# A change to a kernel

A Trainium2 kernel in raw Bass. Each change is traced through the code before it is run; then its result is given, and at the end why.

## The inputs

From the reference program:

~~~python
kernel_name = 'mk_flamingo_gated_d2_seqx_r8_b06e83'
~~~

The reference program's inputs, by name, type and shape:

~~~text
x: float32 [8, 256, 128]
ctx_1024: float32 [8, 512, 128]
g_xattn: float32 [2]
g_ffn: float32 [2]
L0_xattn_Wq: float32 [128, 128]
L0_xattn_bq: float32 [128]
L0_xattn_Wk: float32 [128, 128]
L0_xattn_bk: float32 [128]
L0_xattn_Wv: float32 [128, 128]
L0_xattn_bv: float32 [128]
L0_xattn_Wo: float32 [128, 128]
L0_xattn_bo: float32 [128]
L0_ffn_gate_w: float32 [8, 128]
L0_ffn_gate_b: float32 [8]
L0_ffn_w1: float32 [8, 512, 128]
L0_ffn_b1: float32 [8, 512]
L0_ffn_w2: float32 [8, 128, 512]
L0_ffn_b2: float32 [8, 128]
L1_xattn_sa_wq: float32 [128, 128]
L1_xattn_sa_bq: float32 [128]
L1_xattn_sa_wk: float32 [128, 128]
L1_xattn_sa_bk: float32 [128]
L1_xattn_sa_wv: float32 [128, 128]
L1_xattn_sa_bv: float32 [128]
L1_xattn_ln1_g: float32 [128]
L1_xattn_ln1_b: float32 [128]
L1_xattn_ca_wq: float32 [128, 128]
L1_xattn_ca_bq: float32 [128]
L1_xattn_ca_wk: float32 [128, 128]
L1_xattn_ca_bk: float32 [128]
L1_xattn_ca_wv: float32 [128, 128]
L1_xattn_ca_bv: float32 [128]
L1_xattn_ln2_g: float32 [128]
L1_xattn_ln2_b: float32 [128]
L1_xattn_fc1_w: float32 [128, 512]
L1_xattn_fc1_b: float32 [512]
L1_xattn_fc2_w: float32 [512, 128]
L1_xattn_fc2_b: float32 [128]
L1_xattn_ln3_g: float32 [128]
L1_xattn_ln3_b: float32 [128]
L1_ffn_g1: float32 [128]
L1_ffn_g2: float32 [128]
L1_ffn_wq: float32 [128, 128]
L1_ffn_wk: float32 [128, 32]
L1_ffn_wv: float32 [128, 32]
L1_ffn_wo: float32 [128, 128]
L1_ffn_gate: float32 [128, 4]
L1_ffn_w1: float32 [4, 128, 384]
L1_ffn_w2: float32 [4, 384, 128]
L1_ffn_w3: float32 [4, 128, 384]
~~~

## The kernel

This version passes the check below. Parts that the changes do not touch are left out, as marked.

~~~python
from contextlib import ExitStack
import numpy as np
import concourse.bass as bass
import concourse.mybir as mybir
from concourse.alu_op_type import AluOpType as ALU
F32 = mybir.dt.float32
BF16 = mybir.dt.bfloat16
ACT = mybir.ActivationFunctionType
AX = mybir.AxisListType
P = 128
D = 128
B = 8
SQ = 256
QT = SQ // P
SC = 512
HEADS = 16
HD = D // HEADS
PARTS = 3
# ... lines 19 to 21 left out
GH = 4
NG = HEADS // GH
VW = 32
SCALE = float(HD) ** -0.5
RING = 8
TWO_ONES = float(np.array(0x3F803F80, np.uint32).view(np.float32))
BIG = -1.0e30
E0, H0 = 8, 512
HALF = B // 2
GT = HALF * QT
# ... lines 32 to 38 stand in the diff
BLK = 512
NBLK = B * SQ // BLK
BT = BLK // P
EPS = 1e-5
EPS_RMS = 1.1920928955078125e-07
class Att:
# ... lines 45 to 47 left out
        self.slots = HEADS * self.kt * SQ // 1024
        self.hps = HEADS // self.slots
        self.gs = self.slots // NG
        self.lead = 2 * self.gs + 1
        self.avs = self.kt // 2
    def units(self, s):
        return 1 if self.rope and s % self.gs else 2
# ... lines 55 to 61 left out
RUNS = [(0, N)]
def att(n):
    return ATTS[n // B]
# ... lines 65 to 77 stand in the diff
        it[11] = [("proj", n, None)]
        it[14] = [("apply", n, None)]
    else:
        it[8] = [("resid", n, None)]
        it[12] = [("apply", n, None)]
    return it
def s_units(n, s, u):
    out = [("S", n, (s, u))]
    a = att(n)
    gs = a.gs
    if u == a.units(s) - 1 and s % gs == gs - 1:
        out.append(("maxsplit", n, s // gs))
    return out
def s_plan(lo, hi):
    plan = {(n, s): [] for n in range(lo, hi) for s in range(att(n).slots)}
    plan[None] = []
# ... lines 94 to 111 left out
def ffn_items():
    it = {}
    def put(n, p, *steps):
        it.setdefault((n, p), []).extend(steps)
# ... lines 116 to 136 left out
    for i in range(NBLK - 1):
        n = 3 * B + 2 * i + 3
        put(n, 3, ("m1.gload", i, None))
        put(n, 8, ("m1.gate", i, None))
        for k in range(5):
            put(n, 9 + k, ("m1.choose", i, k))
    return it
def moe0_items():
    it = {}
    def put(n, p, *steps):
        it.setdefault((n + p // 16, p % 16), []).extend(steps)
    for b in range(B):
        if b % HALF < HALF - 1:
            for p, kind in ((3, "m0.gate"), (6, "m0.choose"), (9, "m0.rank")):
                put(b + 2, p, (kind, b, None))
# ... lines 152 to 189 stand in the diff
WEIGHTS_AT = B + HALF - 1
def body(n, plan):
    a = att(n)
    lo, hi = run_of(n)
    items = {p: [] for p in range(16)}
    def put(p, *steps):
        items[p] += list(steps)
# ... lines 197 to 220 left out
        for p, st in post_items(n - 1).items():
# ... lines 222 to 230 left out
    for k in range(2):
        if 0 <= 2 * (n - WEIGHTS_AT) + k < 2 + 3 * E1:
            put((6, 12)[k], ("weights", n, 2 * (n - WEIGHTS_AT) + k))
    for p in range(16):
        put(p, *MOE0_ITEMS.get((n, p), ()))
        put(p, *FFN_ITEMS.get((n, p), ()))
# ... lines 237 to 258 stand in the diff
    if att(n).kt > 2:
        steps.append(("ksplit", n, 1))
    return steps
def start_steps(plan):
    out = [("loadx", 0, None), ("loadin", 0, None), ("loadx", 1, None), ("loadin", 1, None)]
# ... lines 264 to 273 left out
def moe1_steps():
    n = N - 1
    post = [st for p, sts in sorted(post_items(n).items()) for st in sts]
    lag = 3
# ... lines 278 to 282 left out
        def put(k, *steps):
            extra.setdefault(k, []).extend(steps)
# ... lines 285 to 312 left out
def all_steps():
    out = []
    for lo, hi in RUNS:
        plan = s_plan(lo, hi)
# ... lines 317 to 321 left out
def count(kinds, last=lambda st: True):
    at = {}
    for st in STEPS:
        if st[0] in kinds and last(st):
            at[st] = len(at)
    return at
MISC = count(MISC_KINDS)
SLOT = count(E_KINDS)
UNIT = count(("S",))
# ... lines 331 to 340 left out
    for st, c in RING_AT.items():
# ... lines 342 to 349 left out
RING_AT = count(("E", "f.h", "m1.h"))
# ... lines 351 to 357 left out
def program(nc, dram, outs):
    es = ExitStack()
    with es:
        def sb(name, shape, dt=F32):
            return es.enter_context(nc.sbuf_tensor(name, shape, dt))
        def sem(name):
            return es.enter_context(nc.semaphore(name))
# ... lines 365 to 378 left out
        NEXT = {"att1": "att2", "att2": "ffn", "att3": "moe1"}
# ... lines 380 to 383 left out
        e_ps = es.enter_context(nc.psum_tensor("e_ps", [P, 2, 1024], F32))
        s_ps = es.enter_context(nc.psum_tensor("s_ps", [P, 2, 512], F32))
        av_ps = es.enter_context(nc.psum_tensor("av_ps", [P, 512], F32))
        misc = es.enter_context(nc.psum_tensor("misc", [P, 512], F32))
# ... lines 388 to 402 left out
        ropes = sb("ropes", [P, 4, SQ])
        maskb = sb("maskb", [P, 2, P], BF16)
        nhalf = sb("nhalf", [P, BT])
# ... lines 406 to 412 stand in the diff
        w3_1 = wbig[:, E1 * H1:2 * E1 * H1].rearrange("p (e h) -> p e h", e=E1)
        w2_1 = wbig[:, 2 * E1 * H1:3 * E1 * H1].rearrange("p (e t d) -> p e t d", e=E1, t=H1 // P)
        fc1 = wbig[:, 3 * E1 * H1:3 * E1 * H1 + HF]
        fc2 = wbig[:, 3 * E1 * H1 + HF:3 * E1 * H1 + 2 * HF].rearrange("p (t d) -> p t d", t=HF // P)
# ... lines 417 to 445 left out
        aT = sb("aT", [P, SQ])
# ... lines 447 to 449 left out
        nT = sb("nT", [P, SQ])
        tmp = sb("tmp", [P, 512])
        mask_f = tmp[:, 0:2 * P].rearrange("p (a b) -> p a b", a=2)
        def norm_set(name, t):
            return {"stats": sb(f"{name}_stats", [P, t, 6]), "mv": sb(f"{name}_mv", [P, t, 2]),
                    "rin": sb(f"{name}_rin", [P, t]), "rstd": sb(f"{name}_rstd", [P, t])}
        LX, LA, LF = norm_set("lx", QT), norm_set("la", QT), norm_set("lf", BT)
        FB = sb("FB", [P, 6, BLK])
        OT4 = OT[:, :, :, :].rearrange("p a g c -> p (a g c)").rearrange("p (n c) -> p n c", n=4)
        def as_rows(buf):
# ... lines 460 to 466 stand in the diff
        f_x, f_res, f_res2, f_out = FB[:, 0, :], as_rows(FB[:, 1, :]), as_rows(FB[:, 4, :]), as_rows(FB[:, 5, :])
        m1_g = [FB[:, 5, :], FB[:, 3, :]]
        m1_x = [FB[:, 0, :], OT4[:, 0, :]]
        m1_res = [as_rows(FB[:, 1, :]), as_rows(OT4[:, 1, :])]
# ... lines 471 to 481 left out
        m0_hid = sb("m0_hid", [P, 2, H0 // P * TILE])
# ... lines 483 to 485 left out
        rank = sb("rank", [P, GT])
# ... lines 487 to 510 left out
        x_rstd = sem("x_rstd")
# ... lines 512 to 520 left out
        s_drained = sem("s_drained")
# ... lines 522 to 525 left out
        misc_filled = sem("misc_filled")
        misc_drained = sem("misc_drained")
        q_ready = sem("q_ready")
        k_ready = sem("k_ready")
        q_split = sem("q_split")
        k_split = sem("k_split")
        max_split = sem("max_split")
        stats_ready = sem("stats_ready")
        rstd_ready = sem("rstd_ready")
        norm_ready = sem("norm_ready")
        f_stats = sem("f_stats")
        f_rstd = sem("f_rstd")
        x_stored = [sem("x_stored0"), sem("x_stored1")]
# ... lines 539 to 544 stand in the diff
        m0_win = [sem(f"m0_win{k}") for k in range(WRING)]
        m0_xin = [sem("m0_xin0"), sem("m0_xin1")]
        m0_ystored = [sem("m0_ystored0"), sem("m0_ystored1")]
# ... lines 548 to 561 left out
        m1_stored = [sem("m1_stored0"), sem("m1_stored1")]
        FIRST = 16 * 6
        VECS = 16
# ... lines 565 to 570 stand in the diff
            return g * len(range(k % WRING, NT, WRING)) + k // WRING
        def f_stat(i, s):
            return 3 * i + s + 1
        block = es.enter_context(nc.Block())
        @block.sync
        def _(sp):
            def first(dst, src):
                sp.dma_start(dst, src).then_inc(first_loaded, 16)
            def late(dst, src):
                sp.dma_start(dst, src).then_inc(late_loaded, 16)
            def step(kind, n, arg):
                if kind in ("loadx", "loadin", "qstore", "kstore", "loadqk", "maxT", "loadres", "nT", "weights", "xstore"):
                    att_step(kind, n, arg)
                elif kind == "m0.xload":
                    if arg == 0:
                        sp.wait_ge(m0_sent, 16 * GT * (n + 1))
                    if m0_tile(n, arg):
                        prev = (n, arg - 2) if arg >= 2 else (n - 1, NT - 1 if (NT - 1) % 2 == arg else NT - 2)
# ... lines 589 to 596 stand in the diff
                    for m in (2 * B + 2 * n, 2 * B + 2 * n + 1):
                        sp.wait_ge(out_stored[m % 2], out_count(m))
# ... lines 599 to 604 left out
                elif kind == "f.store":
                    if arg == 0:
                        sp.wait_ge(f_stats, f_stat(n, 1))
                        sp.dma_start(block_rows("x3", n), f_res2).then_inc(f_stored, 16)
                    elif arg == 1:
# ... lines 610 to 616 stand in the diff
                        sp.wait_ge(out_stored[m % 2], out_count(m))
                    if n < 2:
                        sp.wait_ge(f_stored, 48 * NBLK)
                    else:
                        sp.wait_ge(misc_filled, MISC[("m1.gate", n - 2, None)] + 1)
                    sp.dma_start(m1_g[n % 2], feat["moe1"][:, n * BLK:(n + 1) * BLK]).then_inc(m1_gin[n % 2], 16)
                elif kind == "m1.load":
# ... lines 624 to 628 left out
                    elif n == 1:
                        sp.wait_ge(misc_filled, MISC[("ctx", N - 1, 1)] + 1)
# ... lines 631 to 636 left out
            def att_step(kind, n, arg):
                a, par, b = att(n), n % 2, n % B
                if kind == "weights":
                    if arg == 0:
                        sp.wait_ge(misc_filled, MISC[("m0.down", B // HALF - 1, NT - 1)] + 1)
# ... lines 642 to 644 left out
                    else:
                        k = arg - 2
                        dst, src = ((w1_1, "w1_1"), (w3_1, "w3_1"), (w2_1, "w2_1"))[k // E1]
                        sp.dma_start(dst[:, k % E1], dram[src][:, k % E1]).then_inc(w1_loaded, 16)
# ... lines 649 to 672 left out
                elif kind == "qstore":
                    sp.wait_ge(q_split, n + 1)
# ... lines 675 to 677 left out
                    dst = q_scr[par].rearrange("(t r) p c -> p t r c", r=PARTS)
                    for t in range(PARTS):
                        src = qp[:, t, :].unsqueeze(1).to_broadcast([P, PARTS, SQ])
                        sp.dma_start(dst[:, t, :, :], src).then_inc(q_stored[par], 16)
                elif kind == "kstore":
                    sp.wait_ge(k_split, n + 1)
                    dst = k_parts(par, a.keys).rearrange("(r t) p c -> p r t c", r=PARTS)
                    for r in range(PARTS):
                        sp.dma_start(dst[:, r, :, :], kp[:, :, 0:a.keys]).then_inc(k_stored[par], 16)
                elif kind == "loadqk":
# ... lines 688 to 696 left out
                    sp.wait_ge(k_stored[par], 48 * (n // 2 + 1))
                    k_src = k_parts(par, a.keys).rearrange("t (d h) c -> (t d) h c", h=HEADS)
# ... lines 699 to 705 stand in the diff
                    if a.name == "att1":
# ... lines 707 to 713 stand in the diff
                    sp.dma_start(batch_rows(RES[a.name][1], b), own[:, par, :, :]).then_inc(out_stored[par], 16)
                    if a.name in NEXT:
                        dst = feat[NEXT[a.name]].rearrange("p (b c) -> b p c", c=SQ)
                        sp.dma_start(dst[b], nT[:, :]).then_inc(out_stored[par], 16)
# ... lines 718 to 739 left out
            for g in range(B // HALF):
                blank = dram["blank"].unsqueeze(0).to_broadcast([NT, TILE, D])
                sp.dma_start(xs_rows[g].rearrange("(n r) d -> n r d", r=TILE), blank).then_inc(blank_stored, 16)
            for st in STEPS[4:]:
                step(*st)
            sp.wait_ge(m1_stored[0], 16 * NBLK // 2)
# ... lines 746 to 817 stand in the diff
                    po.indirect_dma_start(out=xs_rows[n], out_offset=index, in_=zg[:, arg, :], in_offset=None) \
# ... lines 819 to 825 stand in the diff
                    for t in range(QT):
                        j = QT * (n % HALF) + t
                        index = bass.IndirectOffsetOnAxis(ap=ypos[:, g, j:j + 1], axis=0)
# ... lines 829 to 835 stand in the diff
                step(*st)
        @block.scalar
        def _(act):
# ... lines 839 to 848 left out
            def step(kind, n, arg):
                st = (kind, n, arg)
                if kind == "E":
# ... lines 852 to 854 left out
                    dst, src = prob[:, RING_AT[st] % RING, :], e_ps[:, c % 2, :]
                    if a.rope:
                        dst = dst.rearrange("p (h c) -> p h c", h=a.hps)[:, :, 0:SQ + P]
                        src = src.rearrange("p (h c) -> p h c", h=a.hps)[:, :, 0:SQ + P]
                    act.activation(dst, src, ACT.Exp).then_inc(e_drained, 1)
# ... lines 860 to 862 left out
                elif kind == "xT":
                    act.wait_ge(misc_filled, MISC[st] + 1)
                    act.activation(inT[:, n % 2, :], misc[:, 0:SQ], ACT.Copy).then_inc(misc_drained, 1)
                elif kind == "q" and not att(n).rope:
# ... lines 867 to 874 left out
                    act.sem_inc(misc_drained, 1)
                elif kind == "k" and not att(n).rope:
# ... lines 877 to 885 left out
                    act.sem_inc(misc_drained, 1)
                elif kind == "maxT":
# ... lines 888 to 891 left out
                    act.activation(mrow[:, arg % 2, :], misc[0:PARTS * GH, :].bitcast(BF16)[:, 0:SQ], ACT.Copy) \
                        .then_inc(misc_drained, 1)
                elif kind == "aT":
                    act.wait_ge(misc_filled, MISC[st] + 1)
                    act.activation(aT[:, :], misc[:, 0:SQ], ACT.Copy).then_inc(misc_drained, 1)
                elif kind == "nT":
                    act.wait_ge(misc_filled, MISC[st] + 1)
                    if 0 < n <= B:
                        act.wait_ge(misc_filled, MISC[("m0.gate", n - 1, None)] + 1)
                    elif n:
                        act.wait_ge(out_stored[1 - n % 2], out_count(n - 1))
                    act.activation(nT[:, :], misc[:, 0:SQ], ACT.Copy).then_inc(misc_drained, 1)
# ... lines 904 to 906 left out
                elif kind == "m0.xT":
# ... lines 908 to 910 left out
                    act.activation(xs_T[:, arg % 2, :], misc[:, 0:TILE], ACT.Copy).then_inc(misc_drained, 1)
                elif kind == "m0.h":
                    c = SLOT[st]
                    act.wait_ge(e_filled, c + 1)
                    if arg >= 2:
                        act.wait_ge(misc_filled, MISC[("m0.down", n, arg - 2)] + 1)
                    for t in range(H0 // P):
                        b1 = w_0[:, arg % WRING, 2 * H0 + t:2 * H0 + t + 1]
# ... lines 919 to 930 stand in the diff
                    prob_free(st)
                    for u in range(2):
# ... lines 933 to 940 left out
                elif kind == "f.nT":
# ... lines 942 to 944 left out
                    act.activation(fT, misc[:, :], ACT.Copy).then_inc(misc_drained, 1)
                elif kind == "m1.choose" and arg == 0:
                    act.wait_ge(exp_in, n + 1)
                    act.activation(lg3[:, :, 0:E1], lg2[:, :, 0:E1], ACT.Exp).then_inc(exp_out, 1)
# ... lines 949 to 955 left out
                elif kind == "m1.y":
                    act.wait_ge(av_filled, GROUP[st] + 1)
                    if n:
                        act.wait_ge(misc_filled, MISC[("m1.back", n - 1, None)] + 1)
# ... lines 960 to 963 left out
        def _(ve):
# ... lines 965 to 976 left out
            def apply_norm(L, dst, src, t, rms=False):
                mv, rstd = L["mv"], L["rstd"]
# ... lines 979 to 1012 left out
            def att_step(kind, n, arg):
                st, a, par = (kind, n, arg), att(n), n % 2
                if kind == "S":
# ... lines 1016 to 1024 left out
                    elif a.rope:
                        k = s % a.gs * a.units(0) + u
                        dst = nmax[:, g, 1, 2 * k - 2:2 * k] if k else nmax[:, g, 0, :]
# ... lines 1028 to 1049 left out
                elif kind in ("q", "k") and a.rope:
                    first = 0 if kind == "q" else 2
                    dst, parts, ready = (qf, qp, q_ready) if kind == "q" else (kf, kp, k_ready)
# ... lines 1053 to 1063 left out
                elif kind == "v":
# ... lines 1065 to 1069 left out
                    dst = Vx[:, par, 0:a.kt, :, 0:HD]
# ... lines 1071 to 1087 left out
                elif kind in ("resid", "proj"):
# ... lines 1089 to 1095 left out
                    else:
# ... lines 1097 to 1104 left out
                        else:
                            ve.tensor_tensor(new, src, old, ALU.add).then_inc(misc_drained, 1)
                    stats_of(LA, newres[:, par, :, :], QT).then_inc(stats_ready, 1)
                elif kind == "apply":
                    ve.drain()
                    ve.wait_ge(rstd_ready, n + 1)
                    dst = normed[:, par, :, :]
                    if a.tail == "gate":
                        if n >= HALF:
                            ve.wait_ge(m0_sent, 16 * GT * (n // HALF))
                        j = QT * (n % HALF)
                        apply_norm(LA, zg[:, j:j + QT, :], newres[:, par, :, :], QT).then_inc(norm_ready, 1)
                    else:
# ... lines 1118 to 1121 left out
                        if a.tail == "rms":
                            ve.tensor_tensor(dst, t3, over("att3_g", QT), ALU.mult).then_inc(norm_ready, 1)
                        else:
                            ve.tensor_tensor(t4, t3, over(a.name + "_g", QT), ALU.mult)
                            ve.drain()
                            ve.tensor_tensor(dst, t4, over(a.name + "_b", QT), ALU.add).then_inc(norm_ready, 1)
            def moe0_step(kind, n, arg):
                st, j = (kind, n, arg), QT * (n % HALF)
                if kind == "m0.gate":
# ... lines 1131 to 1135 left out
                    ve.tensor_tensor(lg[:, 0:QT, :], src, gb0[:, :].unsqueeze(1).to_broadcast([P, QT, E0]), ALU.add) \
                        .then_inc(misc_drained, 1)
# ... lines 1138 to 1141 left out
                elif kind == "m0.rank":
# ... lines 1143 to 1148 left out
                    if n % HALF:
                        ve.tensor_tensor(got, src, cum[:, :].unsqueeze(1).to_broadcast(bc), ALU.add)
                        ve.drain()
                        ve.tensor_tensor(cum[:, :], cum[:, :], total, ALU.add).then_inc(misc_drained, 1)
                    else:
                        ve.tensor_copy(got, src)
                        ve.tensor_copy(cum[:, :], total).then_inc(misc_drained, 1)
# ... lines 1156 to 1159 left out
                elif kind == "m0.plan":
# ... lines 1161 to 1184 left out
                    else:
                        w = pl[:, 0:GT * E0].rearrange("p (j e) -> p j e", j=GT)
                        ve.tensor_tensor(w, ohs[:, :, :], te[:, :].unsqueeze(1).to_broadcast([P, GT, E0]), ALU.mult)
                        ve.drain()
                        ve.tensor_reduce(yb[:, :], w, AX.X, ALU.add)
# ... lines 1190 to 1201 stand in the diff
                    ve.wait_ge(f_loaded, 48 * (n + 1))
                    ve.drain()
                    ve.tensor_tensor(f_res, as_rows(misc[:, :]), f_res, ALU.add).then_inc(misc_drained, 1)
                elif kind == "f.stat":
                    stats_of(LF, f_res2 if arg == 1 else f_res, BT).then_inc(f_stats, 1)
                elif kind == "f.norm":
                    ve.wait_ge(f_rstd, f_stat(n, 0))
# ... lines 1209 to 1219 left out
                elif kind == "f.again":
                    ve.wait_ge(f_rstd, f_stat(n, 1))
                    apply_norm(LF, f_res, f_res2, BT)
                elif kind == "f.rms":
                    ve.wait_ge(f_rstd, f_stat(n, 2))
                    apply_norm(LF, f_out, f_res, BT, rms=True)
                elif kind == "f.gain1":
                    ve.drain()
                    ve.tensor_tensor(f_out, f_out, over("g1", BT), ALU.mult).then_inc(f_normed, 1)
            def moe1_step(kind, n, arg):
                st, par = (kind, n, arg), n % 2
                if kind == "m1.gate":
                    ve.wait_ge(misc_filled, MISC[st] + 1)
                    ve.drain()
                    ve.tensor_copy(lg[:, :, 0:E1], misc[:, 0:BT * E1].rearrange("p (t e) -> p t e", e=E1)) \
                        .then_inc(misc_drained, 1)
                elif kind == "m1.choose":
# ... lines 1237 to 1241 left out
                    if arg == 0:
                        ve.tensor_reduce(mx[:, :], l, AX.X, ALU.max)
                        ve.drain()
                        ve.tensor_tensor(l2, l, wide(mx), ALU.subtract).then_inc(exp_in, 1)
# ... lines 1246 to 1259 left out
                    else:
# ... lines 1261 to 1268 left out
                        ve.tensor_tensor(comb[:, n, :, :], l3, wide(mn), ALU.mult).then_inc(m1_chosen, 1)
                elif kind == "m1.spread":
                    ve.wait_ge(misc_filled, MISC[st] + 1)
                    ve.tensor_copy(ohTf[0:E1, :], misc[0:E1, :]).then_inc(misc_drained, 1)
                elif kind == "m1.mask":
# ... lines 1274 to 1276 left out
                    if k >= 0:
                        ve.wait_ge(e_filled, SLOT[("m1.h", k // E1, (k % E1, T1 - 1))] + 1)
                    ve.drain()
                    ve.tensor_tensor(xe[arg % 2], m1_x[par], misc[:, :], ALU.mult).then_inc(misc_drained, 1)
                elif kind == "m1.h":
# ... lines 1282 to 1284 left out
                    ve.tensor_tensor(prob[:, RING_AT[st] % RING, 0:BLK], prob[:, RING_AT[st] % RING, 0:BLK],
                                     prob[:, RING_AT[st] % RING, BLK:2 * BLK], ALU.mult).then_inc(m1_gated, 1)
# ... lines 1287 to 1299 left out
        def _(pe):
# ... lines 1301 to 1313 left out
            def turn(dst, src, tiles):
                for t in range(tiles):
                    last = pe.transpose(dst[:, t * P:t * P + P], src(t), ident[:, :])
                return last
            def att_step(kind, n, arg):
# ... lines 1319 to 1370 left out
                elif kind == "AV":
                    g, t0 = arg
                    if t0 == 0:
                        pe.wait_ge(e_drained, slot(n, (g + 1) * a.gs - 1) + 1)
# ... lines 1375 to 1386 left out
                elif kind == "xT":
                    pe.wait_ge(x_normed, n + 1)
                    turn(misc, lambda t: xn[:, t, :], QT).then_inc(misc_filled, 1)
# ... lines 1390 to 1407 left out
                elif kind == "maxT":
                    pe.wait_ge(max_split, NG * n + arg + 1)
# ... lines 1410 to 1413 left out
                elif kind == "ctx":
                    if arg == 0:
                        pe.wait_ge(av_drained, group(n, NG - 1) + 1)
                    turn(misc, lambda g: OT[:, par, g, arg * P:arg * P + P], NG).then_inc(misc_filled, 1)
                elif kind == "aT":
                    turn(misc, lambda t: att_o[:, t, :], QT).then_inc(misc_filled, 1)
# ... lines 1420 to 1424 left out
                elif kind == "nT":
                    pe.wait_ge(norm_ready, n + 1)
                    src = zg[:, QT * (n % HALF):QT * (n % HALF) + QT, :] if a.tail == "gate" else normed[:, par, :, :]
                    turn(misc, lambda t: src[:, t, :], QT).then_inc(misc_filled, 1)
            def moe0_step(kind, n, arg):
# ... lines 1430 to 1447 left out
                elif kind == "m0.xT":
                    pe.wait_ge(m0_xin[arg % 2], 16 * (m0_tile(n, arg) + 1))
                    turn(misc, lambda t: xs_in[:, arg % 2, t, :], QT).then_inc(misc_filled, 1)
# ... lines 1451 to 1457 stand in the diff
                                         xs_T[:, arg % 2, :], start=True, stop=True)
# ... lines 1459 to 1472 stand in the diff
                    c = SLOT[st]
                    if n == 0:
                        pe.wait_ge(w1_loaded, W1)
# ... lines 1476 to 1490 left out
                elif kind == "f.back":
                    pe.wait_ge(av_drained, GROUP[("f.down", n, None)] + 1)
                    turn(misc, lambda t: ysb[:, t * P:t * P + P], BT).then_inc(misc_filled, 1)
                elif kind == "f.nT":
                    pe.wait_ge(f_normed, n + 1)
                    turn(misc, lambda t: f_out[:, t, :], BT).then_inc(misc_filled, 1)
            def moe1_step(kind, n, arg):
# ... lines 1498 to 1509 left out
                elif kind == "m1.mask":
                    sel = ident[0:E1, arg:arg + 1].to_broadcast([E1, P])
                    pe.matmul(misc[:, :], sel, ohTf[0:E1, :], start=True, stop=True).then_inc(misc_filled, 1)
                elif kind == "m1.h":
                    c, (e, t) = SLOT[st], arg
# ... lines 1515 to 1521 stand in the diff
                              stop=True).then_inc(e_filled, 1)
                elif kind == "m1.down":
                    e, t = arg
# ... lines 1525 to 1535 left out
                elif kind == "m1.back":
                    pe.wait_ge(av_drained, GROUP[("m1.y", n, None)] + 1)
                    turn(misc, lambda t: ysb[:, t * P:t * P + P], BT).then_inc(misc_filled, 1)
            for st in STEPS:
                step(*st)
def kernel(**inputs):
# ... lines 1542 to 1568 left out
    cos, sin = np.repeat(cos, HEADS, axis=0), np.repeat(sin, HEADS, axis=0)
    ropes = np.stack([cos * f32(SCALE), sin * f32(SCALE), cos, sin], axis=1)
    i, k = np.arange(P)[:, None], np.arange(P)[None, :]
    masks = np.stack([np.where(k > i, BIG, 0.0), np.where(i > k, BIG, 0.0)], axis=1)
# ... lines 1573 to 1580 stand in the diff
    host = {
        "x": c(a["x"].reshape(B * SQ, D)),
        "ctxT": c(a["ctx_1024"].transpose(0, 2, 1)),
# ... lines 1584 to 1602 left out
~~~

## The check

Each version is built for the chip and then run in the instruction-level simulator with its race detector on. The run must end, and the outputs must be finite and agree with the reference within bounds. A version can fail by a data race, a semaphore race, a deadlock, NaN or inf, wrong values, a read of memory that it has not written, or a refusal by the build. The simulator fills memory that was never written with NaN and refuses most reads of bytes that still belong to an earlier tile.

## Change 1, to the kernel above

~~~diff
--- before.py
+++ after.py
@@ -32,7 +32,7 @@
 TILE = 256
 NT = HALF * SQ // TILE + E0 - 1
 WRING = 4
-WCOLS = 2 * H0 + 8
+WCOLS = 2 * H0 + H0 // P + D
 E1, H1 = 4, 384
 T1 = H1 // P
 HF = 512
@@ -65,13 +65,13 @@
 def run_of(n):
     return next((lo, hi) for lo, hi in RUNS if lo <= n < hi)
 MISC_KINDS = ("xT", "q", "k", "v", "maxT", "ctx", "aT", "proj", "nT", "f.back", "f.nT", "m0.gate", "m0.rank",
-              "m0.xT", "m0.down", "m0.back", "m1.gate", "m1.spread", "m1.mask", "m1.back")
+              "m0.xT", "m0.down", "m1.gate", "m1.spread", "m1.mask", "m1.back")
 E_KINDS = ("E", "m0.h", "f.h", "m1.h")
 def post_items(n):
     a = att(n)
     if n < B and n % HALF == HALF - 1:
-        return {4: [("ctx", n, 0)], 5: [("ctx", n, 1)], 6: [("aT", n, None)], 8: [("proj", n, None)],
-                10: [("apply", n, None)], 11: [("nT", n, None)]}
+        return {4: [("ctx", n, 0)], 5: [("ctx", n, 1)], 6: [("aT", n, None)], 7: [("proj", n, None)],
+                9: [("apply", n, None)], 10: [("nT", n, None)]}
     it = {6: [("ctx", n, 0)], 7: [("ctx", n, 1)], 15: [("nT", n, None)]}
     if a.wo:
         it[8] = [("aT", n, None)]
@@ -152,38 +152,53 @@
     for g in range(B // HALF):
         last = HALF * g + HALF - 1
         n = last + 1
-        for p, kind in ((12, "m0.gate"), (13, "m0.choose"), (14, "m0.rank")):
+        for p, kind in ((11, "m0.gate"), (12, "m0.choose"), (13, "m0.rank")):
             put(n, p, (kind, last, None))
         for k in range(3):
-            put(n, 15 + k, ("m0.plan", g, k))
-        n += 1
-        put(n, 0, ("m0.wload", g, 0), ("m0.wload", g, 1))
+            put(n, 14 + k, ("m0.plan", g, k))
+        for k in range(WRING):
+            put(n, 16 + k // 2, ("m0.wload", g, k))
         for j in range(GT):
-            put(n, 2 + j // 4, ("m0.scatter", g, j))
-        put(n, 4, ("m0.wload", g, 2), ("m0.wload", g, 3), ("m0.xload", g, 0), ("m0.xload", g, 1))
+            put(n, 17 + j // 2, ("m0.scatter", g, j))
+        p = TILES_AT
+        put(n, p - 2, ("m0.xload", g, 0), ("m0.xload", g, 1))
         for k in range(NT):
-            p = 5 + 4 * k // 3
-            put(n, p, ("m0.xT", g, k))
+            if k + WRING < NT:
+                put(n, p + k + 3, ("m0.wload", g, k + WRING))
             if k + 2 < NT:
-                put(n, p, ("m0.xload", g, k + 2))
-            put(n, p + 1, ("m0.h", g, k))
-            put(n, p + 2, ("m0.down", g, k))
-            if k + WRING < NT:
-                put(n, p + 2, ("m0.wload", g, k + WRING))
-            put(n, p + 3, ("m0.back", g, k))
+                put(n, p + k + 1, ("m0.xload", g, k + 2))
+        p += NT + 3
         m = B + HALF * g
-        put(m - 2, 9, ("loadx", m, None))
-        put(m - 2, 11, ("xstat", m, None), ("loadx", m + 1, None))
-        put(m - 2, 13, ("xapply", m, None), ("xT", m, None))
-        put(m - 2, 14, ("q", m, None), ("qsplit", m, None), ("xstore", m, None))
-        put(m - 2, 15, ("k", m, None), ("ksplit", m, 0), ("xstat", m + 1, None))
-        put(m - 1, 0, ("qstore", m, None))
-        put(m - 1, 2, ("kstore", m, None))
+        put(n, p, ("loadx", m, None))
+        put(n, p + 1, ("loadx", m + 1, None))
+        put(n, p + 2, ("xstat", m, None))
+        put(n, p + 4, ("xapply", m, None))
+        put(n, p + 5, ("xT", m, None), ("xstore", m, None))
+        put(n, p + 6, ("q", m, None), ("qsplit", m, None), ("xstat", m + 1, None))
+        put(n, p + 7, ("k", m, None), ("ksplit", m, 0))
+        put(n, p + 9, ("qstore", m, None))
+        put(n, p + 11, ("kstore", m, None))
+    return it
+def tile_items():
+    it = {}
+    for g in range(B // HALF):
+        n = HALF * g + HALF
+        for p in range(NT + 2):
+            steps = []
+            if 0 <= p - 1 < NT:
+                steps.append(("m0.h", g, p - 1))
+            if 0 <= p - 2 < NT:
+                steps.append(("m0.down", g, p - 2))
+            if p < NT:
+                steps.append(("m0.xT", g, p))
+            it[(n + (TILES_AT + p) // 16, (TILES_AT + p) % 16)] = steps
     return it
 def opens_half(n):
     return B <= n < 2 * B and n % HALF == 0
 FFN_ITEMS = ffn_items()
+TILES_AT = 24
 MOE0_ITEMS = moe0_items()
+TILE_ITEMS = tile_items()
 QUARTERS = 4
 QH = HEADS // QUARTERS
 PARTS_AT = (0, 3, 7, 11)
@@ -237,22 +252,35 @@
     out = []
     per = 16 // a.slots
     for s in range(a.slots):
-        out.append(("E", n, s))
         ahead = [(m, t, u) for m, t in plan[(n, s)] for u in range(att(m).units(t))]
-        for x in ahead[0:1]:
-            out += s_units(*x)
-        out += items[per * s]
-        for x in ahead[1:-1]:
-            out += s_units(*x)
+        units = [s_units(*x) for x in ahead]
         if s >= a.gs:
-            out += [("AV", n, (s // a.gs - 1, x)) for x in range(a.avs) if (x + 1) * a.gs // a.avs - 1 == s % a.gs]
+            units += [[("AV", n, (s // a.gs - 1, x))] for x in range(a.avs) if (x + 1) * a.gs // a.avs - 1 == s % a.gs]
         elif n > lo:
             p = att(n - 1)
-            out += [("AV", n - 1, (NG - 1, x)) for x in range(p.avs) if (x + 1) * a.gs // p.avs - 1 == s]
-        for x in ahead[1:][-1:]:
-            out += s_units(*x)
-        if per == 2:
-            out += items[per * s + 1]
+            units += [[("AV", n - 1, (NG - 1, x))] for x in range(p.avs) if (x + 1) * a.gs // p.avs - 1 == s]
+        chunks = [[]]
+        for p in range(per * s, per * s + per):
+            for st in TILE_ITEMS.get((n, p), []):
+                if st[0] == "m0.h":
+                    units.insert(1, [st])
+                else:
+                    items[p].append(st)
+            for st in items[p]:
+                if st[0] in MISC_KINDS:
+                    chunks.append([])
+                chunks[-1].append(st)
+        out.append(("E", n, s))
+        out += weave(units, chunks)
+    return out
+def weave(units, chunks):
+    out = list(chunks[0])
+    rest = chunks[1:]
+    for k in range(max(len(units), len(rest))):
+        if k < len(units):
+            out += units[k]
+        if k < len(rest):
+            out += rest[k]
     return out
 def project(n):
     steps = [("q", n, None), ("qsplit", n, None), ("k", n, None), ("ksplit", n, 0)]
@@ -406,7 +434,7 @@
         epss = sb("epss", [P, 2, BT])
         zeros = sb("zeros", [P, QT, GH])
         zero8 = zeros[:, :, :]
-        wbig = sb("wbig", [P, 3 * E1 * H1 + 2 * HF])
+        wbig = sb("wbig", [P, max(3 * E1 * H1 + 2 * HF, WRING * WCOLS + GT * D)])
         w_0 = wbig[:, 0:WRING * WCOLS].rearrange("p (r c) -> p r c", r=WRING)
         zg = wbig[:, WRING * WCOLS:WRING * WCOLS + GT * D].rearrange("p (t d) -> p t d", t=GT)
         w1_1 = wbig[:, 0:E1 * H1].rearrange("p (e h) -> p e h", e=E1)
@@ -460,7 +488,6 @@
             return buf.rearrange("p (t d) -> p t d", t=BT)
         xs_in = FB[:, 0, :].rearrange("p (a t d) -> p a t d", a=2, t=QT)
         xs_T = FB[:, 1, :].rearrange("p (a c) -> p a c", a=2)
-        ys_T = FB[:, 2, :].rearrange("p (a c) -> p a c", a=2)
         ys_out = FB[:, 3, :].rearrange("p (a t d) -> p a t d", a=2, t=QT)
         yg = FB[:, 4, :].rearrange("p (a t d) -> p a t d", a=2, t=QT)
         ysb, fT = FB[:, 2, :], FB[:, 3, :]
@@ -539,6 +566,7 @@
         z_stored = sem("z_stored")
         blank_stored = sem("blank_stored")
         below_made = sem("below_made")
+        pool_made = sem("pool_made")
         m0_chosen = sem("m0_chosen")
         m0_planned = sem("m0_planned")
         m0_sent = sem("m0_sent")
@@ -565,6 +593,8 @@
         LATE = 16 * 8
         W1 = 16 * (2 + 3 * E1)
         Y_EVEN, Y_ODD = (NT + 1) // 2, NT // 2
+        def wait_drained(eng, st):
+            eng.wait_ge(misc_drained, MISC[st] + 1)
         def m0_tile(g, k):
             return g * (Y_ODD if k % 2 else Y_EVEN) + k // 2
         def w_uses(g, k):
@@ -589,8 +619,8 @@
                         sp.wait_ge(misc_filled, MISC[("m0.xT",) + prev] + 1)
                     src = xs_rows[n][arg * TILE:(arg + 1) * TILE, :].rearrange("(t p) d -> p t d", p=P)
                     sp.dma_start(xs_in[:, arg % 2, :, :], src).then_inc(m0_xin[arg % 2], 16)
-                elif kind == "m0.back":
-                    sp.wait_ge(misc_drained, MISC[(kind, n, arg)] + 1)
+                elif kind == "m0.down":
+                    wait_drained(sp, (kind, n, arg))
                     dst = ys_rows[n][arg * TILE:(arg + 1) * TILE, :].rearrange("(t p) d -> p t d", p=P)
                     sp.dma_start(dst, ys_out[:, arg % 2, :, :]).then_inc(m0_ystored[arg % 2], 16)
                 elif kind == "f.load":
@@ -610,7 +640,7 @@
                         sp.wait_ge(f_stats, f_stat(n, 2))
                         sp.dma_start(block_rows("z4", n), f_res).then_inc(f_stored, 16)
                     else:
-                        sp.wait_ge(misc_drained, MISC[("f.nT", n, None)] + 1)
+                        wait_drained(sp, ("f.nT", n, None))
                         sp.dma_start(feat["att3"][:, n * BLK:(n + 1) * BLK], fT).then_inc(f_stored, 16)
                 elif kind == "m1.gload":
                     for m in (3 * B + 2 * n, 3 * B + 2 * n + 1):
@@ -699,7 +729,7 @@
                     sp.dma_start(k_heads(a.keys)[0:ROWS, par, hs, :], k_src[:, hs, :]) \
                         .then_inc(qk_loaded[par][arg], 16)
                 elif kind == "maxT":
-                    sp.wait_ge(misc_drained, MISC[(kind, n, arg)] + 1)
+                    wait_drained(sp, (kind, n, arg))
                     sp.dma_start(Qst[MROW:MROW + PARTS, par, GH * arg:GH * arg + GH, :], mrow[:, arg % 2, :]) \
                         .then_inc(rows_landed[arg % 2], 16)
                 elif kind == "loadres":
@@ -707,7 +737,7 @@
                         sp.wait_ge(z_stored, 16 * (b + 1))
                     sp.dma_start(res[:, par, :, :], batch_rows(RES[a.name][0], b)).then_inc(res_loaded[par], 16)
                 elif kind == "nT":
-                    sp.wait_ge(misc_drained, MISC[(kind, n, arg)] + 1)
+                    wait_drained(sp, (kind, n, arg))
                     if a.tail == "gate":
                         sp.wait_ge(stats_ready, n + 1)
                     own = newres if a.tail != "affine" else normed
@@ -746,72 +776,84 @@
             sp.wait_ge(m1_stored[1], 16 * NBLK // 2)
         @block.gpsimd
         def _(po):
+            made = [0]
+            def counted(instruction):
+                made[0] += 1
+                instruction.then_inc(pool_made, 1)
+            def settled():
+                po.wait_ge(pool_made, made[0])
             for tile, value in ((nhalf[:, :], -0.5), (epss[:, 0, :], EPS), (epss[:, 1, :], EPS_RMS), (zero8, 0.0)):
-                po.memset(tile, value)
-                po.drain()
+                counted(po.memset(tile, value))
+            settled()
             def split(src, parts, r, c0, c1, sem_in, need):
-                po.drain()
                 po.wait_ge(sem_in, need)
-                po.tensor_tensor(r[:, c0:c1], src[:, c0:c1], parts[:, 0, c0:c1], ALU.subtract)
-                po.drain()
-                po.tensor_copy(parts[:, 1, c0:c1], r[:, c0:c1])
-                po.drain()
+                counted(po.tensor_tensor(r[:, c0:c1], src[:, c0:c1], parts[:, 0, c0:c1], ALU.subtract))
+                settled()
+                counted(po.tensor_copy(parts[:, 1, c0:c1], r[:, c0:c1]))
+                settled()
                 return po.tensor_tensor(parts[:, 2, c0:c1], r[:, c0:c1], parts[:, 1, c0:c1], ALU.subtract)
             def rsqrt(L, t, rms):
                 mv, rin, rstd = L["mv"], L["rin"], L["rstd"]
                 if rms:
-                    po.tensor_tensor(rin[:, 0:t], mv[:, 0:t, 0], mv[:, 0:t, 0], ALU.mult)
-                    po.drain()
-                    po.tensor_tensor(rin[:, 0:t], rin[:, 0:t], mv[:, 0:t, 1], ALU.add)
-                    po.drain()
-                    po.tensor_tensor(rin[:, 0:t], rin[:, 0:t], epss[:, 1, 0:t], ALU.add)
+                    counted(po.tensor_tensor(rin[:, 0:t], mv[:, 0:t, 0], mv[:, 0:t, 0], ALU.mult))
+                    settled()
+                    counted(po.tensor_tensor(rin[:, 0:t], rin[:, 0:t], mv[:, 0:t, 1], ALU.add))
+                    settled()
+                    counted(po.tensor_tensor(rin[:, 0:t], rin[:, 0:t], epss[:, 1, 0:t], ALU.add))
                 else:
-                    po.tensor_tensor(rin[:, 0:t], mv[:, 0:t, 1], epss[:, 0, 0:t], ALU.add)
-                po.drain()
+                    counted(po.tensor_tensor(rin[:, 0:t], mv[:, 0:t, 1], epss[:, 0, 0:t], ALU.add))
+                settled()
                 return po.tensor_tensor(rstd[:, 0:t], rin[:, 0:t], nhalf[:, 0:t], ALU.pow)
             def step(kind, n, arg):
                 if kind == "qsplit":
+                    po.wait_ge(q_split, n)
                     split(qf, qp, rq, 0, SQ, q_ready, n + 1).then_inc(q_split, 1)
                 elif kind == "ksplit":
+                    po.wait_ge(k_split, n)
                     last = split(kf, kp, rk, SQ * arg, SQ * arg + SQ, k_ready, n + 1)
                     if arg == att(n).kt // 2 - 1:
                         last.then_inc(k_split, 1)
+                    else:
+                        counted(last)
                 elif kind == "maxsplit":
                     a, g = att(n), NG * n + arg
-                    po.drain()
-                    po.wait_ge(s_drained, UNIT[("S", n, ((arg + 1) * a.gs - 1, a.units((arg + 1) * a.gs - 1) - 1))] + 1)
+                    last_slot = (arg + 1) * a.gs - 1
+                    po.wait_ge(max_split, g)
+                    po.wait_ge(s_drained, UNIT[("S", n, (last_slot, a.units(last_slot) - 1))] + 1)
                     if g >= 4:
                         po.wait_ge(rows_landed[arg % 2], 16 * (g // 2) - 16)
                     src = nmax[:, arg, :, :]
                     r3 = mres[:, 0, :].rearrange("p (a b) -> p a b", a=QT)
                     dst = mparts[:, arg, :, :, :]
-                    po.tensor_tensor(dst[:, :, 0, :], src, zero8, ALU.add)
-                    po.drain()
-                    po.tensor_tensor(r3, src, dst[:, :, 0, :], ALU.subtract)
-                    po.drain()
-                    po.tensor_copy(dst[:, :, 1, :], r3)
-                    po.drain()
+                    counted(po.tensor_tensor(dst[:, :, 0, :], src, zero8, ALU.add))
+                    settled()
+                    counted(po.tensor_tensor(r3, src, dst[:, :, 0, :], ALU.subtract))
+                    settled()
+                    counted(po.tensor_copy(dst[:, :, 1, :], r3))
+                    settled()
                     po.tensor_tensor(dst[:, :, 2, :], r3, dst[:, :, 1, :], ALU.subtract).then_inc(max_split, 1)
                 elif kind == "xstat":
-                    po.drain()
+                    po.wait_ge(x_rstd, n)
                     po.wait_ge(x_stats, n + 1)
                     rsqrt(LX, QT, False).then_inc(x_rstd, 1)
                 elif kind in ("resid", "proj"):
-                    po.drain()
+                    po.wait_ge(rstd_ready, n)
                     po.wait_ge(stats_ready, n + 1)
                     rsqrt(LA, QT, att(n).tail == "rms").then_inc(rstd_ready, 1)
+                elif kind == "f.stat":
+                    po.wait_ge(f_rstd, f_stat(n, arg) - 1)
+                    po.wait_ge(f_stats, f_stat(n, arg))
+                    rsqrt(LF, BT, arg == 2).then_inc(f_rstd, 1)
                 elif kind == "m0.wload":
-                    po.drain()
                     po.wait_ge(m0_planned, 2 * n + 1)
                     if arg >= WRING:
-                        po.wait_ge(misc_drained, MISC[("m0.down", n, arg - WRING)] + 1)
+                        wait_drained(po, ("m0.down", n, arg - WRING))
                     elif n:
-                        po.wait_ge(misc_drained, MISC[("m0.down", n - 1, NT - 1)] + 1)
+                        wait_drained(po, ("m0.down", n - 1, NT - 1))
                     index = bass.IndirectOffsetOnAxis(ap=widx[:, n, arg:arg + 1], axis=0)
                     po.indirect_dma_start(out=w_0[:, arg % WRING, :], out_offset=None, in_=dram["w_0"], in_offset=index) \
                         .then_inc(m0_win[arg % WRING], 16)
                 elif kind == "m0.scatter":
-                    po.drain()
                     po.wait_ge(m0_planned, 2 * n + 2)
                     po.wait_ge(blank_stored, 16 * B // HALF)
                     index = bass.IndirectOffsetOnAxis(ap=ypos[:, n, arg:arg + 1], axis=0)
@@ -819,7 +861,6 @@
                         .then_inc(m0_sent, 16)
                 elif kind == "loadx" and n >= B:
                     par, g = n % 2, (n - B) // HALF
-                    po.drain()
                     po.wait_ge(m0_ystored[0], 16 * Y_EVEN * (g + 1))
                     po.wait_ge(m0_ystored[1], 16 * Y_ODD * (g + 1))
                     po.wait_ge(x_stats, n - 1)
@@ -829,7 +870,6 @@
                         po.indirect_dma_start(out=yg[:, par, t, :], out_offset=None, in_=ys_rows[g], in_offset=index) \
                             .then_inc(y_back[par], 16)
                 elif kind == "f.stat":
-                    po.drain()
                     po.wait_ge(f_stats, f_stat(n, arg))
                     rsqrt(LF, BT, arg == 2).then_inc(f_rstd, 1)
             for st in STEPS:
@@ -919,12 +959,6 @@
                         last = act.activation(m0_hid[:, arg % 2, t * TILE:(t + 1) * TILE],
                                               e_ps[:, c % 2, t * TILE:(t + 1) * TILE], ACT.Relu, bias=b1)
                     last.then_inc(e_drained, 1)
-                elif kind == "m0.down":
-                    act.wait_ge(misc_filled, MISC[st] + 1)
-                    if arg >= 2:
-                        act.wait_ge(misc_filled, MISC[("m0.back", n, arg - 2)] + 1)
-                    b2 = w_0[:, arg % WRING, 2 * H0 + 4:2 * H0 + 5]
-                    act.activation(ys_T[:, arg % 2, :], misc[:, 0:TILE], ACT.Identity, bias=b2).then_inc(misc_drained, 1)
                 elif kind == "f.h":
                     c = SLOT[st]
                     act.wait_ge(e_filled, c + 1)
@@ -1190,12 +1224,13 @@
                         ve.drain()
                         ve.scalar_tensor_tensor(out=ypos[:, n, :], in0=yb[:, :], scalar=float(TILE), in1=rank[:, :],
                                                 op0=ALU.mult, op1=ALU.add).then_inc(m0_planned, 1)
-                elif kind == "m0.back":
+                elif kind == "m0.down":
                     ve.wait_ge(misc_filled, MISC[st] + 1)
                     if m0_tile(n, arg):
                         ve.wait_ge(m0_ystored[arg % 2], 16 * m0_tile(n, arg))
                     src = misc[:, 0:QT * D].rearrange("p (t d) -> p t d", t=QT)
-                    ve.tensor_copy(ys_out[:, arg % 2, :, :], src).then_inc(misc_drained, 1)
+                    b2 = w_0[:, arg % WRING, 2 * H0 + H0 // P:WCOLS].unsqueeze(1).to_broadcast([P, QT, D])
+                    ve.tensor_tensor(ys_out[:, arg % 2, :, :], src, b2, ALU.add).then_inc(misc_drained, 1)
             def ffn_step(kind, n, arg):
                 if kind == "f.back":
                     ve.wait_ge(misc_filled, MISC[(kind, n, None)] + 1)
@@ -1451,7 +1486,7 @@
                 elif kind == "m0.h":
                     c = SLOT[st]
                     pe.wait_ge(m0_win[arg % WRING], 16 * (w_uses(n, arg) + 1))
-                    pe.wait_ge(misc_drained, MISC[("m0.xT", n, arg)] + 1)
+                    wait_drained(pe, ("m0.xT", n, arg))
                     pe.wait_ge(e_drained, c - 1)
                     for t in range(H0 // P):
                         last = pe.matmul(e_ps[:, c % 2, t * TILE:(t + 1) * TILE], w_0[:, arg % WRING, t * P:t * P + P],
@@ -1459,14 +1494,13 @@
                     last.then_inc(e_filled, 1)
                 elif kind == "m0.down":
                     pe.wait_ge(e_drained, SLOT[("m0.h", n, arg)] + 1)
-                    for t in range(H0 // P):
-                        w2 = w_0[:, arg % WRING, H0 + t * P:H0 + t * P + P]
-                        last = pe.matmul(misc[:, 0:TILE], w2, m0_hid[:, arg % 2, t * TILE:(t + 1) * TILE],
-                                         start=t == 0, stop=t == H0 // P - 1)
+                    for t in range(QT):
+                        for x in range(H0 // P):
+                            tokens = m0_hid[:, arg % 2, x * TILE + t * P:x * TILE + t * P + P]
+                            last = pe.matmul(misc[:, t * D:t * D + D], tokens,
+                                             w_0[:, arg % WRING, H0 + x * P:H0 + x * P + P], start=x == 0,
+                                             stop=x == H0 // P - 1)
                     last.then_inc(misc_filled, 1)
-                elif kind == "m0.back":
-                    pe.wait_ge(misc_drained, MISC[("m0.down", n, arg)] + 1)
-                    turn(misc, lambda t: ys_T[:, arg % 2, t * P:t * P + P], QT).then_inc(misc_filled, 1)
             def ffn_step(kind, n, arg):
                 st = (kind, n, arg)
                 if kind == "f.h":
@@ -1515,7 +1549,7 @@
                     if e == 0 and t == 0:
                         pe.wait_ge(m1_loaded[par], 48 * (n // 2 + 1))
                     if t == 0:
-                        pe.wait_ge(misc_drained, MISC[("m1.mask", n, e)] + 1)
+                        wait_drained(pe, ("m1.mask", n, e))
                     pe.wait_ge(e_drained, c - 1)
                     pe.matmul(e_ps[:, c % 2, 0:BLK], w1_1[:, e, t * P:t * P + P], m1_x[par], start=True, stop=True)
                     pe.matmul(e_ps[:, c % 2, BLK:2 * BLK], w3_1[:, e, t * P:t * P + P], xe[e % 2], start=True,
@@ -1573,8 +1607,8 @@
     w_0 = np.concatenate([
         a["L0_ffn_w1"].transpose(0, 2, 1),
         a["L0_ffn_w2"].transpose(0, 2, 1).reshape(E0, H0 // P, P, D).transpose(0, 2, 1, 3).reshape(E0, P, H0),
-        a["L0_ffn_b1"].reshape(E0, H0 // P, P).transpose(0, 2, 1), a["L0_ffn_b2"][:, :, None],
-        np.zeros((E0, P, 3), f32)], axis=2)
+        a["L0_ffn_b1"].reshape(E0, H0 // P, P).transpose(0, 2, 1), np.broadcast_to(a["L0_ffn_b2"][:, None, :], (E0, P, D))],
+        axis=2)
     tri = (np.arange(E0)[None, :] <= np.arange(E0)[:, None]).reshape(1, -1)
     m0c = np.concatenate([i, np.broadcast_to(np.arange(HALF) * TILE, (P, HALF)), np.broadcast_to(np.arange(NT), (P, NT)),
                           np.broadcast_to(tri, (P, E0 * E0)), i < k], axis=1)
~~~

### Trace

1. The hunks in order:
   - WCOLS goes from 1032 to 1024+4+128 = 1156.
   - `MISC_KINDS` drops `m0.back`, and the last-of-half post items move up.
   - `moe0_items` is rescheduled, and a new `tile_items` places `m0.xT`, `m0.h` and `m0.down` one position per tile.
   - `body` builds `units` and `chunks` and calls `weave`.
   - `wbig` is resized and `ys_T` goes.
   - New semaphore `pool_made`; helper `wait_drained`.
   - The sync engine stores on `m0.down`.
   - GpSimd drains become `counted`/`settled`, with new self-waits, and an earlier `f.stat` branch.
   - ACT `m0.down` is removed; VectorE drains it with a row bias.
   - TensorE `m0.down` produces token-major output.
   - The host w_0 carries b2 broadcast.

2. Sizes. `wbig` is max(3*4*384+1024 = 5632, 4*1156+8*128 = 5648) = 5648 floats, 64 bytes more per partition. The total cannot be formed, and the growth is small. Host width: 512+512+4+128 = 1156, equal to WCOLS. The b2 slice 1028:1156 is 128 wide and matches D.

3. TensorE `m0.down`: t=0 writes misc columns 0:128 over x=0..3, then t=1 writes 128:256. Does the second `start` harm the first group? The groups run one after the other, and the Trainium skill's PSUM page says that a first matmul clears bits, not data, so t=0's finished sums stay. `tokens` is [hidden 128, token 128] and w2 is [hidden, D], giving [token, D]. VectorE reads misc as (t d), one PSUM input plus one SBUF input: legal.

4. The removed ACT `m0.down` held a wait on `m0.back` for `ys_T`; that buffer is gone. `ys_out` reuse is still held by `m0_ystored`. The w slot is read by VectorE before `misc_drained`, and `m0.wload` waits on `("m0.down", n, arg - WRING)` drained. That closes slot reuse.

5. GpSimd counting. `settled()` waits for `made[0]`, the total of every counted instruction issued, so no subset can satisfy it. `rsqrt` on LX: the last `pow` increments `x_rstd` rather than `pool_made`; the next use waits `x_rstd >= n`, so rin is free. `f.stat`: for i=0, s=0 it waits f_rstd >= 0; for s=1 it waits >= 1. The old branch below it is unreachable and has the same target. `ksplit` arg 0 with two pieces is counted, and arg 1's `settled` covers it before `k_split`. `maxsplit` waits `max_split >= g`, which protects mres. Nothing fails here.

6. Tile schedule. NT = 4*256/256+8-1 = 11. For g, position p (0..12) lands at n = 4g+4+(24+p)//16, slot position (24+p)%16. g=0: n=5 positions 8..15, then n=6 positions 0..4. g=1: n=9 positions 8..15, then n=10 positions 0..4. The steps per p are h(p-1), down(p-2), xT(p).

7. How many positions share a slot? `per = 16 // a.slots`, and `slots = HEADS * kt * SQ // 1024` = 4*kt: kt=4 gives per=1, kt=2 gives per=2. The kt of n=8..15 is in lines left out, but printed lines bear on it. For m = B + HALF*g, `moe0_items` puts only `("ksplit", m, 0)` and then `("kstore", m)`. `k_split` is incremented only when `arg == att(n).kt // 2 - 1`, and `project` adds `("ksplit", n, 1)` when kt > 2. With kt=4 the kstore at m=8 would lack its increment from these lines. Also only `loadx` is placed for m, no `loadin`, so the keys come from x itself, 256 of them. Hence kt=2, per=2, gs=2, avs=1 for n=9.

8. Per=1 first (the case kt=4 for n=5). A slot holds h(p-1), down(p-2), xT(p). `units.insert(1, [h(p-1)])` needs xT(p-1), issued in the preceding slot. This order works.

9. Per=2 at n=9, slot s=5, positions 10 and 11, tile p = 2 and 3. The loop `for p in range(per * s, per * s + per)` runs inside one slot:
   - p=10: `units.insert(1, [h1])`; items gain down0, xT2.
   - p=11: `units.insert(1, [h2])`; items gain down1, xT3.

   The second insert goes in front of the first. Is there an element at index 0? For s=5 >= gs, the condition `(x + 1) * a.gs // a.avs - 1 == s % a.gs` gives 1 == 1, so at least `AV` is there even if no S unit is planned. Units: [u0], [h2], [h1] or [u0], [h2], [h1], further units.

10. Chunks for that slot: down0 and xT2 are both in `MISC_KINDS`, so each opens a chunk: rest = [down0], [xT2], [down1], [xT3], possibly with others in front. `weave` emits k=0: u0, down0; k=1: h2, then xT2 at the earliest. So h2 precedes xT2 in STEPS. Any additional misc item in front only pushes xT2 later.

11. Does h2 truly need xT2? TensorE's `m0.h` says `wait_drained(pe, ("m0.xT", n, arg))`, that is `misc_drained >= MISC[("m0.xT", 1, 2)] + 1`. MISC numbers by STEPS order, and each such drain follows a `misc_filled` that TensorE itself makes through `turn(misc, ...).then_inc(misc_filled, 1)`. `for st in STEPS: step(*st)` puts that transpose behind h2's wait on the same engine's stream. No other engine issues it, and the count cannot arrive early because later misc fills are behind the wait too. TensorE stops there for ever.

12. Could an earlier slot stop it first? At s=4, h0 is at index 1 and xT0 is in rest; if an aT item leads, xT0 falls behind h0 as well. Whether that layer has `wo` is left out. Either way the symptom is the same, and it would come at n=9. If layer 0 also had kt=2 the stop would come at n=5.

13. Weighing. The buffers, the counted waits and the new bias path hold. The TensorE self-wait at g=1 follows on every schedule once kt=2 for n=8..15, which the single `ksplit` supports; the one uncertainty is the unprinted class table. The forecast is a deadlock, with TensorE waiting in `m0.h` for a transpose it has yet to issue.

Verdict before the run: it deadlocks (chance of passing: 14 in 100).

### Result

The version deadlocked.

~~~text
DeadlockException: Deadlock detected!
simulate(): machine quiescent with 5 timeline(s) still parked — deadlock:
  Core 0: PE waits for ACT, ACT waits for PE.
  Core 0: PE is stuck at I-13788 (EventSemaphore, just before kernel.py:1492): misc_drained (Sem139) is 169 and must be >= 171. ACT I-5206 (Activation, kernel.py:951) would add 1, but comes 10 instructions after I-5194, where ACT is stuck; 294 more instructions would add to it.
  Core 0: ACT is stuck at I-5194 (EventSemaphore, just before kernel.py:959): e_filled (Sem134) is 154 and must be >= 155. PE I-13792 (Matmult, kernel.py:1492) would add 1, but comes 4 instructions after I-13788, where PE is stuck; 307 more instructions would add to it.
  Core 0: DVE is stuck at I-8300 (EventSemaphore, just before kernel.py:1233): misc_filled (Sem138) is 169 and must be >= 170. PE I-13802 (Matmult, kernel.py:1500) would add 1, but comes 13 instructions after I-13788, where PE is stuck; 294 more instructions would add to it.
  Core 0: PL is stuck at I-2747 (RegisterMove, just before kernel.py:854): misc_drained (Sem139) is 169 and must be >= 170. ACT I-5206 (Activation, kernel.py:951) would add 1, but comes 10 instructions after I-5194, where ACT is stuck; 294 more instructions would add to it.
  Core 0: SP is stuck at I-634 (DMACopy, kernel.py:625): misc_drained (Sem139) is 169 and must be >= 170. ACT I-5206 (Activation, kernel.py:951) would add 1, but comes 10 instructions after I-5194, where ACT is stuck; 294 more instructions would add to it.
~~~

## Trying a fix

Steps 9 to 11 hold: PE is stuck at `wait_drained` in `m0.h`, misc_drained 169 of 171, while the `m0.down` fill DVE awaits (misc_filled 170) lies behind it. `units.insert(1, [st])` set it off; this repair keeps `m0.h` in item order.

~~~diff
--- before.py
+++ after.py
@@ -262,11 +262,7 @@
         chunks = [[]]
         for p in range(per * s, per * s + per):
-            for st in TILE_ITEMS.get((n, p), []):
-                if st[0] == "m0.h":
-                    units.insert(1, [st])
-                else:
-                    items[p].append(st)
+            items[p] += TILE_ITEMS.get((n, p), [])
             for st in items[p]:
-                if st[0] in MISC_KINDS:
+                if st[0] in MISC_KINDS or st[0] == "m0.h":
                     chunks.append([])
                 chunks[-1].append(st)
~~~

Each `m0.h` now opens its own chunk and `weave` never reorders chunks, so `m0.xT` of a tile precedes its `m0.h`, and that its `m0.down`, with one or two positions per slot. Counts come from the new STEPS and stay consistent. Score and `AV` units move earlier against tile steps, also in the first half that already ran; a dependency in left-out lines, or a fault later in the run, is the remaining risk. Passing is likely. Chance of passing: 82 in 100.

The patched version passed the check.

The run confirms that item order lets the program finish with right values; it was not run on a chip. The patch cures the fault and keeps the one-position-per-tile schedule. It gives up the fixed place of `m0.h` behind the first unit, in both halves. No run tested one half alone. No other printed line inserts tile steps into `units`.

## Why change 1 failed

The rule is in the code: TensorE's `m0.h` waits at `wait_drained(pe, ("m0.xT", n, arg))`, and TensorE issues that transpose itself, in the order of `STEPS`. Before the change all three tile steps stood in `items`, one position apart, and `body` emitted positions in order. The change put `m0.h` in `units` and the transposes in `chunks`. With two positions in a slot, the second `units.insert(1, [st])` puts the later tile's `m0.h` near the front of `units`, while that tile's `m0.xT` waits its turn among the chunks.

A chip would hang too: the Trainium skill's page on hangs names unsatisfiable waits as a cause, and the printed code with the message shows this one to be such a wait: the drain it needs can only follow a fill that TensorE issues after it.

The trace in hindsight. The forecast was right. Steps 9 to 11 decided it. Step 10 lists down0 before h2 but allows others in front; the message puts the down fill behind the stuck `m0.h`, so one misc chunk likely led, from lines left out. Step 7 inferred two positions per slot from `ksplit`, and step 8 took one at n=5. If slots below n=8 number 16 per step, `SLOT` gives h2 at n=9 the index 128 + 11 + 8 + 6 + 1 = 154, which fits ACT's wait for 155. That count also bears on step 12's doubt: on it h0 had already passed, so s=4 was likely not the stop.

To carry over. When a schedule written per position is merged into slots holding several positions, run one slot with two of them by hand. Check that every step waiting on a same-engine step still comes after it in the issued list.
